# A change to a kernel

A Trainium2 kernel in Tile for eight cores. Each change is traced through the code before it is run; then its result is given, and at the end why.

## The inputs

From the reference program:

~~~python
kernel_name = 'mk_seq_preln_d1_jaxref_r8_923712'
_drawn_inputs = setup_float32
def setup_float32(seed: int=0):
    np.random.seed(seed)
    _w = jnp.asarray
    def _L0_attn_setup():
        import jax, jax.numpy as jnp
        import numpy as np
        D_MODEL = 128
        D_STATE = 16
        D_CONV = 4
        EXPAND = 2
        D_INNER = EXPAND * D_MODEL
        DT_RANK = (D_MODEL + 15) // 16
        BATCH = 2
        SEQLEN = 256
        key = jax.random.key(0)
        ks = jax.random.split(key, 8)
        s = lambda k, shape, scale: jax.random.normal(k, shape, dtype=jnp.float32) * scale
        return {'x': s(ks[0], (BATCH, SEQLEN, D_MODEL), 1.0), 'W_in': s(ks[1], (D_MODEL, 2 * D_INNER), D_MODEL ** (-0.5)), 'conv_w': s(ks[2], (D_INNER, 1, D_CONV), 0.3), 'conv_b': jnp.zeros((D_INNER,), dtype=jnp.float32), 'W_x': s(ks[3], (D_INNER, DT_RANK + 2 * D_STATE), D_INNER ** (-0.5)), 'W_dt': s(ks[4], (DT_RANK, D_INNER), 2.0 * DT_RANK ** (-0.5)), 'b_dt': s(ks[5], (D_INNER,), 0.1), 'A_log': jnp.log(jnp.tile(jnp.arange(1, D_STATE + 1, dtype=jnp.float32), (D_INNER, 1))), 'D': jnp.ones((D_INNER,), dtype=jnp.float32), 'W_out': s(ks[6], (D_INNER, D_MODEL), D_INNER ** (-0.5))}
    _L0_attn_in = _L0_attn_setup()
    def _L0_ffn_setup():
        import jax, jax.numpy as jnp
        import numpy as np
        B, T, C = (4, 256, 128)
        E, FF, TOPK = (8, 256, 2)
        key = jax.random.key(0)
        k1, k2, k3, k4 = jax.random.split(key, 4)
        s_in = 1.0 / np.sqrt(C)
        s_ff = 1.0 / np.sqrt(FF)
        return {'x': jax.random.normal(k1, (B, T, C), dtype=jnp.float32), 'gate_w': jax.random.normal(k2, (E, C), dtype=jnp.float32) * s_in, 'w1': jax.random.normal(k3, (E, FF, C), dtype=jnp.float32) * s_in, 'w2': jax.random.normal(k4, (E, C, FF), dtype=jnp.float32) * s_ff}
    _L0_ffn_in = _L0_ffn_setup()
    _d = {'L0_attn_x': _L0_attn_in['x'], 'L0_attn_W_in': _L0_attn_in['W_in'], 'L0_attn_conv_w': _L0_attn_in['conv_w'], 'L0_attn_conv_b': _L0_attn_in['conv_b'], 'L0_attn_W_x': _L0_attn_in['W_x'], 'L0_attn_W_dt': _L0_attn_in['W_dt'], 'L0_attn_b_dt': _L0_attn_in['b_dt'], 'L0_attn_A_log': _L0_attn_in['A_log'], 'L0_attn_D': _L0_attn_in['D'], 'L0_attn_W_out': _L0_attn_in['W_out'], 'L0_ffn_gate_w': _L0_ffn_in['gate_w'], 'L0_ffn_w1': _L0_ffn_in['w1'], 'L0_ffn_w2': _L0_ffn_in['w2']}
    _x0 = _d['L0_attn_x']
    _d['L0_attn_x'] = jax.random.normal(jax.random.fold_in(jax.random.key(0), 1), (32, 256, 128), dtype=_x0.dtype)
    del _x0
    return _d
def setup_float32(seed=0):
    import zlib
    import numpy as np
    out = dict(_drawn_inputs(seed))
    spreads = {'L0_attn_conv_b': (0.0, 0.1), 'L0_attn_D': (1.0, 0.2)}
    factors = {'L0_attn_b_dt': 3.332}
    for name, (base, spread) in spreads.items():
        noise = np.random.default_rng([zlib.crc32(name.encode()), seed]).standard_normal(out[name].shape)
        drawn = base * np.exp(spread * noise) if base else spread * noise
        out[name] = jnp.asarray(drawn.astype(out[name].dtype))
    for name, factor in factors.items():
        out[name] = (out[name] * factor).astype(out[name].dtype)
    return out
def setup_inputs():
    return {k: jnp.asarray(v).astype(jnp.bfloat16) for k, v in setup_float32(0).items()}
~~~

## The kernel

This version passes the check below.

~~~python
import concourse.bass as bass
import concourse.tile as tile
from concourse import mybir
from contextlib import ExitStack
F32 = mybir.dt.float32
BF = mybir.dt.bfloat16
AF = mybir.ActivationFunctionType
ALU = mybir.AluOpType
ET = mybir.EngineType
PSUM = bass.MemoryType.PSUM
NE = 8
NS = 16
UNITS = [(0, 1), (1, 1), (2, 1), (3, 1)]
def tok(ap, j):
    base = (j // 2) * 256
    return ap[:, base + j % 2:base + 256:2]
def input_shard_spec():
    return {"L0_attn_x": (("core_a", "core_b", "hbm"), None, None)}
def kernel(tc, ins, outs):
    nc = tc.nc
    out = outs[0]
    x_d = ins["L0_attn_x"]
    groups = [list(range(8))]
    nu = len(UNITS)
    with ExitStack() as es:
        cp = es.enter_context(tc.sbuf_pool(name="const", bufs=1))
        hp = es.enter_context(tc.sbuf_pool(name="head", bufs=2))
        wp = es.enter_context(tc.sbuf_pool(name="work", bufs=2))
        dp = es.enter_context(tc.tile_pool(name="dscr", bufs=1, space=bass.MemoryType.DRAM))
        pb = es.enter_context(tc.tile_pool(name="pb", bufs=3, space=PSUM))
        py = es.enter_context(tc.tile_pool(name="py", bufs=2, space=PSUM))
        pm = es.enter_context(tc.tile_pool(name="pm", bufs=3, space=PSUM))
        x_sb = {}
        for u, (s0, ns) in enumerate(UNITS):
            x_sb[u] = cp.tile([128, 2 * ns, 128], BF, name=f"x{u}")
        def load_x(u, eng):
            s0, ns = UNITS[u]
            eng.dma_start(out=x_sb[u][:].rearrange("p (s j) c -> p s (j c)", j=2),
                          in_=x_d[s0:s0 + ns, :, :].rearrange("s (p j) c -> p s (j c)", j=2))
        load_x(0, nc.sync)
        cw1 = cp.tile([1, 1024], BF, name="cw1")
        nc.scalar.dma_start(out=cw1[:], in_=ins["L0_attn_conv_w"][:, :, :].rearrange("d o k -> o (d k)"))
        w_in = cp.tile([128, 512], BF, name="w_in")
        nc.sync.dma_start(out=w_in[:], in_=ins["L0_attn_W_in"][:, :])
        a_log = cp.tile([128, 2, NS], BF, name="a_log")
        nc.scalar.dma_start(out=a_log[:], in_=ins["L0_attn_A_log"][:, :].rearrange("(j p) n -> p j n", p=128))
        smb = cp.tile([6, 128], BF, name="smb")
        w_x = cp.tile([128, 2, 40], BF, name="w_x")
        w_dt = cp.tile([8, 256], BF, name="w_dt")
        load_x(1, nc.sync)
        for i, k in enumerate(["L0_attn_conv_b", "L0_attn_b_dt", "L0_attn_D"]):
            nc.gpsimd.dma_start(out=smb[2 * i:2 * i + 2, :], in_=ins[k][:].rearrange("(j p) -> j p", p=128))
        nc.sync.dma_start(out=w_x[:], in_=ins["L0_attn_W_x"][:, :].rearrange("(j p) n -> p j n", p=128))
        nc.sync.dma_start(out=w_dt[:], in_=ins["L0_attn_W_dt"][:, :])
        load_x(2, nc.sync)
        load_x(3, nc.sync)
        w_out = cp.tile([128, 2, 128], BF, name="w_out")
        gw = cp.tile([8, 128], BF, name="gw")
        w1 = cp.tile([128, NE, 2, 128], BF, name="w1")
        w2 = cp.tile([128, NE, 256], BF, name="w2")
        ones = cp.tile([128, 128], BF, name="ones")
        nc.vector.memset(ones[:], 1.0)
        ident = cp.tile([128, 128], BF, name="ident")
        nc.gpsimd.affine_select(out=ident[:], in_=ones[:], pattern=[[1, 128]], compare_op=ALU.is_equal,
                                fill=0.0, base=0, channel_multiplier=-1)
        mhalf = cp.tile([128, 4], F32, name="mhalf")
        nc.vector.memset(mhalf[:], -0.5)
        eps = cp.tile([128, 1], F32, name="eps")
        nc.vector.memset(eps[:], 1e-5)
        sm = cp.tile([128, 3, 2], F32, name="sm")
        negA = cp.tile([128, 2, NS], F32, name="negA")
        expA = cp.tile([128, 2, NS], F32, name="expA")
        wk = [cp.tile([128, 4, 128], BF, name=f"wk{i}") for i in range(2)]
        dD = cp.tile([128, 2, 128], BF, name="dD")
        wxT = cp.tile([8, 256], BF, name="wxT")
        wxd = cp.tile([128, 2, 256], BF, name="wxd")
        gT = cp.tile([128, 8], BF, name="gT")
        w1T = cp.tile([128, NE, 256], BF, name="w1T")
        w2T = cp.tile([128, NE, 2, 128], BF, name="w2T")
        def warm(n, w=128):
            ps = pm.tile([128, 128], F32, name="ps_w", tag="mm")
            for i in range(n):
                nc.tensor.matmul(ps[:, 0:w], lhsT=ones[:], rhs=ones[:, 0:w], start=True, stop=True)
        S = {}
        for u, (s0, ns) in enumerate(UNITS):
            S[u] = dict(ntt=2 * ns, T=256 * ns, ns=ns, s0=s0, G=2 // ns)
        clk = {"A": 0.0, "V": 0.0, "P": 0.0, "T": 0.0}
        def E(e, dur, dep=0.0):
            clk[e] = max(clk[e], dep) + dur
            return clk[e] + 0.1
        def vec(n, fast=False):
            return 0.068 + n * (0.00052 if fast else 0.00104)
        def act(n, ptr=False):
            return (0.145 if ptr else 0.055) + n * 0.00083
        def pe(n):
            return n * 0.0005
        def act_free(cost):
            if eptr[0] >= NSTEP or gcur[0] < 0:
                return clk["A"] + cost < clk["V"] + (0.6 if gcur[0] < NSTEP else 0.0)
            return eptr[0] - gcur[0] >= 7 and clk["A"] < clk["V"] + 1.0
        def copy(out_, in_, n, dep, force=None):
            if (act_free(act(n) - vec(n)) if force is None else force == "A"):
                nc.scalar.copy(out_, in_)
                return E("A", act(n), dep)
            nc.vector.tensor_copy(out_, in_)
            return E("V", vec(n), dep)
        def ln_stats(u, src, tag, on_act, dep):
            ntt = S[u]["ntt"]
            st = wp.tile([128, ntt, 6], F32, name="st", tag="st" + tag)
            mv = wp.tile([128, ntt, 2], F32, name="mv", tag="mv" + tag)
            for j in range(ntt):
                nc.vector.bn_stats(out=st[:, j, :], in_=src[:, j, :])
            for j in range(ntt):
                nc.vector.bn_aggr(out=mv[:, j, :], in_=st[:, j, :])
            t = E("V", 0.28 * ntt + 0.1, dep)
            rs = wp.tile([128, ntt], F32, name="rstd", tag="rstd" + tag)
            if on_act:
                nc.scalar.activation(out=rs[:], in_=mv[:, :, 1], func=AF.Ln, bias=eps[:])
                nc.scalar.activation(out=rs[:], in_=rs[:], func=AF.Exp, scale=-0.5)
            else:
                nc.vector.tensor_scalar(out=rs[:], in0=mv[:, :, 1], scalar1=1e-5, scalar2=None, op0=ALU.add)
                nc.gpsimd.tensor_tensor(out=rs[:], in0=rs[:], in1=mhalf[:, 0:ntt], op=ALU.pow)
                t = E("P", 1.0, E("V", 0.07))
            return mv, rs, t
        def ln_apply(u, src, dst, mv, rs, dep):
            ntt = S[u]["ntt"]
            for j in range(ntt):
                nc.vector.tensor_scalar(out=dst[:, j, :], in0=src[:, j, :], scalar1=mv[:, j, 0:1],
                                        scalar2=rs[:, j:j + 1], op0=ALU.subtract, op1=ALU.mult)
            return E("V", 0.22 * ntt, dep)
        def head_a(u):
            d = S[u]
            ntt, ns = d["ntt"], d["ns"]
            mv, rs, t = ln_stats(u, x_sb[u], "a", u == 0, 0.0)
            yield t
            xln = hp.tile([128, ntt, 128], BF, name="xln", tag="xln", bufs=2)
            t = ln_apply(u, x_sb[u], xln, mv, rs, t)
            yield t
            xT = hp.tile([128, ns, 260], BF, name=f"xT{u}", bufs=1)
            nc.gpsimd.memset(xT[:, :, 0:4], 0.0)
            ps = pm.tile([128, ns, 256], BF, name="ps_t", tag="mm")
            for j in range(ntt):
                nc.tensor.transpose(ps[:, j // 2, (j % 2) * 128:(j % 2) * 128 + 128], xln[:, j, :], ident[:])
            t = E("T", pe(128 * ntt), t)
            yield t
            nc.vector.tensor_copy(xT[:, :, 4:260].rearrange("p s (q j) -> p s j q", j=2), ps[:].rearrange("p s (j q) -> p s j q", j=2))
            d["xT"] = xT
            yield E("V", vec(256 * ns), t)
        def head_u(u):
            d = S[u]
            ntt, T, ns, xT = d["ntt"], d["T"], d["ns"], d["xT"]
            uu = d["u"] = hp.tile([128, 2, T], BF, name=f"uu{u}", bufs=1)
            for dt in range(2):
                ps = pm.tile([128, T], F32, name="ps_c", tag="mm")
                for k in range(4):
                    nc.tensor.matmul(ps[:].rearrange("p (s t) -> p s t", s=ns), lhsT=wk[dt][:, k, :],
                                     rhs=xT[:, :, 1 + k:257 + k], start=(k == 0), stop=(k == 3))
                t = E("T", pe(4 * T))
                nc.scalar.activation(out=uu[:, dt, :], in_=ps[:], func=AF.Silu, bias=sm[:, 0, dt:dt + 1])
                t = E("A", act(T, True), t)
                yield t
        def head_r(u):
            d = S[u]
            T, ns = d["T"], d["ns"]
            d["rs"] = hp.tile([128, 2, T], BF, name=f"rs{u}", bufs=1)
            for dt in range(2):
                ps = pm.tile([128, T], F32, name="ps_r", tag="mm")
                nc.tensor.matmul(ps[:].rearrange("p (s t) -> p s t", s=ns), lhsT=w_in[:, 256 + dt * 128:384 + dt * 128],
                                 rhs=d["xT"][:, :, 4:260], start=True, stop=True)
                nc.scalar.activation(out=d["rs"][:, dt, :], in_=ps[:], func=AF.Silu)
                t = E("A", act(T), E("T", pe(T)))
                yield 0.0
        def head_x(u):
            d = S[u]
            ntt, T, uu = d["ntt"], d["T"], d["u"]
            psb = pm.tile([128, ntt, NS], F32, name="ps_B", tag="mm")
            for j in range(ntt):
                for dt in range(2):
                    nc.tensor.matmul(psb[:, j, :], lhsT=tok(uu[:, dt, :], j), rhs=w_x[:, dt, 8:24],
                                     start=(dt == 0), stop=(dt == 1))
            t = E("T", 0.08 * ntt)
            ps = pm.tile([NS, T], F32, name="ps_x", tag="mm")
            for dt in range(2):
                nc.tensor.matmul(ps[:], lhsT=w_x[:, dt, 24:40], rhs=uu[:, dt, :], start=(dt == 0), stop=(dt == 1))
            t2 = E("T", pe(2 * T))
            yield t
            bt = d["bt"] = hp.tile([128, ntt, NS], BF, name=f"bt{u}", bufs=1)
            nc.vector.tensor_copy(bt[:], psb[:])
            E("V", 0.12, t)
            d["diag"] = hp.tile([128, ntt, NS, 128], BF, name=f"diag{u}", bufs=1)
            if u > 0:
                pool_q.append((u, diag_all(u, 4)))
            dbc = hp.tile([NS, T], BF, name=f"dbc{u}", bufs=1)
            t = copy(dbc[:], ps[:], T, t2, "V" if u == 0 else None)
            scr = dp.tile([NS, T], BF, name=f"scr{u}")
            nc.sync.dma_start(out=scr[:], in_=dbc[:])
            crep = d["crep"] = hp.tile([128, NS, T], BF, name=f"crep{u}", bufs=1)
            for q in range(4):
                nc.sync.dma_start(out=crep[:, 4 * q:4 * q + 4, :], in_=scr[4 * q:4 * q + 4, :].partition_broadcast(128))
            yield t
        def head_d(u):
            d = S[u]
            T, uu = d["T"], d["u"]
            dl = d["dl_"] = hp.tile([128, 2, T], BF, name=f"dl{u}", bufs=1)
            for dt in range(2):
                ps = pm.tile([128, T], F32, name="ps_d", tag="mm")
                for j in range(2):
                    nc.tensor.matmul(ps[:], lhsT=wxd[:, j, dt * 128:(dt + 1) * 128], rhs=uu[:, j, :], start=(j == 0), stop=(j == 1))
                nc.scalar.activation(out=dl[:, dt, :], in_=ps[:], func=AF.Softplus, bias=sm[:, 1, dt:dt + 1])
                t = E("A", act(T, True), E("T", pe(2 * T)))
                yield t
        def head_e(u):
            d = S[u]
            ntt, T, ns, dl = d["ntt"], d["T"], d["ns"], d["dl_"]
            du = hp.tile([128, 2, T], BF, name="du", tag="du", bufs=1)
            duT = d["duT"] = hp.tile([128, ntt, 256], BF, name=f"duT{u}", bufs=1)
            pst = pm.tile([128, ntt, 256], BF, name="ps_t2", tag="mm")
            for dt in range(2):
                if dt == 1 and u == 0:
                    warm(6)
                nc.vector.tensor_tensor(out=du[:, dt, :], in0=dl[:, dt, :], in1=d["u"][:, dt, :], op=ALU.mult)
                for j in range(ntt):
                    nc.tensor.transpose(pst[:, j, dt * 128:(dt + 1) * 128], tok(du[:, dt, :], j), ident[:])
            for s in range(ns):
                nc.vector.memset(dl[:, :, s * 256:s * 256 + 1], 1e30)
            d["dl"] = dl
            t = E("V", 2 * vec(T, True) + 0.05)
            d["t_dl"] = t
            t = E("T", pe(T * 2), t)
            yield t
            t = copy(duT[:], pst[:], 2 * T, t, "V" if u == 0 else None)
            d["t_duT"] = t
            d["yg"] = hp.tile([128, 2, T], BF, name=f"yg{u}", bufs=1)
            d["ready"] = True
            yield t
        def diag(u, n0, n1):
            d = S[u]
            for j in range(d["ntt"]):
                nc.gpsimd.affine_select(out=d["diag"][:, j, n0:n1, :], in_=d["bt"][:, j, n0:n1, None].to_broadcast([128, n1 - n0, 128]),
                                        pattern=[[0, n1 - n0], [1, 128]], compare_op=ALU.is_equal, fill=0.0, base=0,
                                        channel_multiplier=-1)
                d["t_diag"] = E("P", 0.1 + 0.122 * (n1 - n0))
                if j == d["ntt"] - 1:
                    d["ndiag"] = n1
                yield 0.0
        def diag_all(u, step):
            for n0 in range(0, NS, step):
                yield from diag(u, n0, n0 + step)
        STEPS = []
        for u in range(nu):
            for dt in range(2):
                for n in range(0, NS, S[u]["G"]):
                    STEPS.append((u, dt, n))
        NSTEP = len(STEPS)
        at_, bt_, ht_, yt = {}, {}, {}, {}
        hct = []
        ygq = []
        eptr = [0]
        def emit_exp():
            k = eptr[0]
            u, dt, n = STEPS[k]
            d = S[u]
            T, G = d["T"], d["G"]
            a = wp.tile([128, G, T], F32, name="a", tag="a", bufs=16)
            for i in range(G):
                nc.scalar.activation(out=a[:, i, :], in_=d["dl"][:, dt, :], func=AF.Exp, scale=negA[:, dt, n + i:n + i + 1])
            at_[k] = (a, E("A", G * (0.188 + 0.00083 * T), d["t_dl"]))
            eptr[0] += 1
        def emit_b(g):
            u, dt, n = STEPS[g]
            d = S[u]
            T, G = d["T"], d["G"]
            b = pb.tile([128, 512], F32, name="b", tag="b")
            for i in range(G):
                for j in range(d["ntt"]):
                    nc.tensor.matmul(tok(b[:, i * T:(i + 1) * T], j), lhsT=d["duT"][:, j, dt * 128:(dt + 1) * 128],
                                     rhs=d["diag"][:, j, n + i, :], start=True, stop=True)
            bt_[g] = (b, E("T", 0.25, max(d["t_duT"], d["t_diag"] if d["ndiag"] <= n + G else 0.0)))
        def emit_scan(g):
            h = wp.tile([128, 512], BF, name="h", tag="h", bufs=8)
            print("SC", g, "V %.1f stall a %.1f b %.1f" % (clk["V"], at_[g][1] - clk["V"], bt_[g][1] - clk["V"]), "A %.1f P %.1f T %.1f" % (clk["A"], clk["P"], clk["T"]), "hct", len(hct), "eptr", eptr[0])
            a, ta = at_.pop(g)
            b, tb = bt_.pop(g)
            nc.vector.tensor_tensor_scan(out=h[:], data0=a[:].rearrange("p g t -> p (g t)"), data1=b[:],
                                         initial=0.0, op0=ALU.mult, op1=ALU.add)
            ht_[g] = (h, E("V", 1.12, max(ta, tb)))
        def emit_hc(g):
            u, dt, n = STEPS[g]
            d = S[u]
            hc = wp.tile([128, 512], BF, name="hc", tag="hc", bufs=10)
            h, th = ht_.pop(g)
            if g < NSTEP - 3 and clk["P"] < clk["V"] + PLAG:
                eng = nc.gpsimd
                t = E("P", 1.11, th)
            else:
                eng = nc.vector
                t = E("V", 0.335, th)
            eng.tensor_tensor(out=hc[:], in0=h[:], in1=d["crep"][:, n:n + d["G"], :].rearrange("p g t -> p (g t)"), op=ALU.mult)
            hct.append((g, hc, t))
        def emit_y():
            g, hc, th = hct.pop(0)
            u, dt, n = STEPS[g]
            d = S[u]
            T, G = d["T"], d["G"]
            if n == 0:
                yt[(u, dt)] = py.tile([128, T], F32, name="y", tag="y")
            y = yt[(u, dt)]
            for i in range(G):
                nc.tensor.matmul(y[:], lhsT=ident[:], rhs=hc[:, i * T:(i + 1) * T], start=(n + i == 0), stop=False)
            t = E("T", pe(512), th)
            if n + G == NS:
                nc.tensor.matmul(y[:], lhsT=dD[:, dt, :], rhs=d["u"][:, dt, :], start=False, stop=True)
                t = E("T", pe(T))
                ygq.append((u, dt, t))
        def emit_yg():
            u, dt, t = ygq.pop(0)
            d = S[u]
            nc.vector.tensor_tensor(out=d["yg"][:, dt, :], in0=yt.pop((u, dt))[:], in1=d["rs"][:, dt, :], op=ALU.mult)
            t = E("V", vec(d["T"]), t)
            if dt == 1:
                tasks.append([t, mk_moe(u)])
        def tail_a(u):
            d = S[u]
            ntt, T = d["ntt"], d["T"]
            po = pm.tile([128, ntt, 128], F32, name="ps_o", tag="mm")
            for j in range(ntt):
                for dt in range(2):
                    nc.tensor.matmul(po[:, j, :], lhsT=tok(d["yg"][:, dt, :], j), rhs=w_out[:, dt, :],
                                     start=(dt == 0), stop=(dt == 1))
            t = E("T", pe(256 * ntt))
            yield t
            x1 = d["x1"] = hp.tile([128, ntt, 128], F32, name="x1")
            nc.vector.tensor_tensor(out=x1[:], in0=po[:], in1=x_sb[u][:], op=ALU.add)
            t = E("V", vec(128 * ntt), t)
            mv, rs, t = ln_stats(u, x1, "b", False, t)
            yield t
            xn = hp.tile([128, ntt, 128], BF, name="xn", tag="xln", bufs=2)
            t = ln_apply(u, x1, xn, mv, rs, t)
            yield t
            ps = pm.tile([128, T], BF, name="ps_t3", tag="mm")
            for j in range(ntt):
                nc.tensor.transpose(ps[:, j * 128:(j + 1) * 128], xn[:, j, :], ident[:])
            t = E("T", pe(T), t)
            yield t
            xnT = d["xnT"] = hp.tile([128, T], BF, name="xnT")
            t = copy(xnT[:], ps[:], T, t)
            yield t
            pr = pm.tile([128, ntt, NE], F32, name="ps_g", tag="mm")
            for j in range(ntt):
                nc.tensor.matmul(pr[:, j, :], lhsT=xnT[:, j * 128:(j + 1) * 128], rhs=gT[:], start=True, stop=True)
            d["pr"] = pr
            d["t_pr"] = E("T", 0.06 * ntt, t)
        def router(u):
            d = S[u]
            ntt = d["ntt"]
            sc = wp.tile([128, ntt, NE], F32, name="sc", tag="sc")
            nc.vector.tensor_copy(sc[:], d["pr"][:])
            mx = wp.tile([128, ntt, 8], F32, name="mx", tag="mx")
            rp = wp.tile([128, ntt, 8], F32, name="rp", tag="rp")
            for j in range(ntt):
                nc.vector.max(out=mx[:, j, :], in_=sc[:, j, :])
            ms = wp.tile([128, ntt], F32, name="ms", tag="ms")
            nc.vector.tensor_tensor(out=ms[:], in0=mx[:, :, 0], in1=mx[:, :, 1], op=ALU.add)
            ex = wp.tile([128, ntt, NE], F32, name="ex", tag="ex")
            nc.vector.scalar_tensor_tensor(out=ex[:], in0=ms[:, :, None].to_broadcast([128, ntt, NE]), scalar=-0.5, in1=sc[:],
                                           op0=ALU.mult, op1=ALU.add)
            nc.vector.memset(mx[:, :, 2:8], 3e38)
            d["t_ex"] = E("V", 0.4 + 0.1 * ntt, d["t_pr"])
            for j in range(ntt):
                nc.vector.match_replace(out=rp[:, j, :], in_to_replace=mx[:, j, :], in_values=sc[:, j, :], imm_value=-3e38)
            nc.vector.tensor_tensor(out=rp[:], in0=rp[:], in1=sc[:], op=ALU.not_equal)
            E("V", 0.1 + 0.15 * ntt)
            d.update(ex=ex, rp=rp)
        def gate_act(u):
            d = S[u]
            nc.scalar.activation(out=d["ex"][:], in_=d["ex"][:], func=AF.Tanh)
            d["t_ex"] = E("A", 0.2, d["t_ex"])
        def gate_fin(u):
            d = S[u]
            ex, rp = d["ex"], d["rp"]
            cw = d["cw"] = hp.tile([128, d["ntt"], NE], F32, name="cw")
            nc.vector.tensor_scalar(out=ex[:], in0=ex[:], scalar1=0.5, scalar2=0.5, op0=ALU.mult, op1=ALU.add)
            nc.vector.tensor_tensor(out=cw[:], in0=ex[:], in1=rp[:], op=ALU.mult)
            E("V", 0.25, d["t_ex"])
        def moe(u, free=False):
            d = S[u]
            ntt, T = d["ntt"], d["T"]
            ph, th = (pb, "b") if free else (pm, "mm")
            acc = py.tile([128, ntt, 128], F32, name="acc", tag="y")
            W = 2 if T == 256 else 1
            hs, pe_, ye, tt = {}, {}, {}, {}
            def up(k):
                hk = wp.tile([128, W, 2, T], BF, name="hs", tag="hs", bufs=3)
                for e in range(W * k, W * k + W):
                    hs[e] = hk[:, e - W * k, :, :]
                    for f in range(2):
                        if W == 1 or f == 0:
                            ps = ph.tile([128, W, T], F32, name="ps_h", tag=th)
                        nc.tensor.matmul(ps[:, f % W, :], lhsT=w1T[:, e, f * 128:(f + 1) * 128], rhs=d["xnT"][:], start=True, stop=True)
                        t = E("T", pe(T))
                        if W == 1:
                            nc.scalar.activation(out=hs[e][:, f, :], in_=ps[:, 0, :], func=AF.Silu)
                            tt[k] = E("A", act(T), t)
                    if W == 2:
                        nc.scalar.activation(out=hs[e], in_=ps[:], func=AF.Silu)
                        tt[k] = E("A", act(2 * T), t)
            def down(k):
                pe_[k] = pm.tile([128, ntt, W, 128], F32, name="ps_e", tag="mm")
                for w in range(W):
                    e = W * k + w
                    for j in range(ntt):
                        for f in range(2):
                            nc.tensor.matmul(pe_[k][:, j, w, :], lhsT=hs[e][:, f, j * 128:(j + 1) * 128], rhs=w2T[:, e, f, :],
                                             start=(f == 0), stop=(f == 1))
                    hs.pop(e)
                return E("T", pe(T * 2 * W), tt[k])
            def scale(k, t):
                ye[k] = wp.tile([128, ntt, W, 128], BF, name="ye", tag="ye", bufs=2)
                src = pe_.pop(k)
                if act_free(0.25 * ntt * W - 0.6):
                    for j in range(ntt):
                        for w in range(W):
                            nc.scalar.activation(out=ye[k][:, j, w, :], in_=src[:, j, w, :], func=AF.Copy, scale=d["cw"][:, j, W * k + w:W * k + w + 1])
                    return E("A", 0.25 * ntt * W, t)
                nc.vector.tensor_tensor(out=ye[k][:], in0=src[:], in1=d["cw"][:, :, W * k:W * k + W, None].to_broadcast([128, ntt, W, 128]), op=ALU.mult)
                return E("V", vec(512), t)
            K = NE // W
            up(0)
            router(u)
            gate_act(u)
            up(1)
            t = down(0)
            yield t
            gate_fin(u)
            for k in range(K):
                t = scale(k, t)
                if k + 2 < K:
                    up(k + 2)
                if k + 1 < K:
                    t2 = down(k + 1)
                yield max(t, t2) if k + 1 < K else t
                y_ = ye.pop(k)
                for w in range(W):
                    nc.tensor.matmul(acc[:], lhsT=ident[:], rhs=y_[:, :, w, :], start=(k == 0 and w == 0), stop=(k == K - 1 and w == W - 1))
                E("T", pe(512), t)
                if k + 1 < K:
                    t = t2
            ob = d["ob"] = hp.tile([128, ntt, 128], BF, name="ob")
            t = clk["T"] + 0.1
            yield t
            nc.vector.tensor_tensor(out=ob[:], in0=acc[:], in1=d["x1"][:], op=ALU.add)
            E("V", vec(128 * ntt), t)
        def send(u):
            d = S[u]
            ntt, ns, s0 = d["ntt"], d["ns"], d["s0"]
            ev = cp.tile([128, 8, ntt * 128], BF, name=f"ev{u}")
            ob = d["ob"]
            with tc.collective(replica_groups=groups, shared_outs=[ev[:]], sems=1) as cc:
                (rv,) = cc.sems
                cc.remote_dma_broadcast_einops(ev[:], ob[:].rearrange("p j c -> p (j c)"), remote_sem=rv, repeat="R p f -> S p R f")
                cc.wait_inc(rv, 16, acquire=[ev[:]])
            ov = out[:, :, :].rearrange("(r s) l c -> r s l c", r=8)
            for s in range(ns):
                nc.sync.dma_start(out=ov[:, s0 + s, :, :].rearrange("r (p j) c -> p r (j c)", j=2),
                                  in_=ev[:, :, s * 256:(s + 1) * 256])
        def setup_a():
            nc.scalar.preload_act_table_set("natural_log_exp_and_others")
        def setup_b():
            nc.scalar.activation(out=expA[:], in_=a_log[:], func=AF.Exp)
            nc.scalar.preload_act_table(AF.Silu)
        def setup_k():
            for dt in range(2):
                pc = pm.tile([128, 128, 4], F32, name="ps_cw", tag="mm")
                nc.tensor.matmul(pc[:].rearrange("p d k -> p (d k)"), lhsT=ones[0:1, :], rhs=cw1[:, dt * 512:(dt + 1) * 512], start=True, stop=True)
                nc.vector.tensor_tensor(out=wk[dt][:], in0=pc[:].rearrange("p d k -> p k d"), in1=w_in[:, None, dt * 128:(dt + 1) * 128].to_broadcast([128, 4, 128]), op=ALU.mult)
                yield 0.0
        def setup_s():
            pg = pm.tile([128, 6], BF, name="ps_sm", tag="mm")
            nc.tensor.transpose(pg[:], smb[:], ident[0:6, 0:6])
            nc.vector.tensor_copy(sm[:].rearrange("p i j -> p (i j)"), pg[:])
        def setup_x():
            pg = pm.tile([8, 256], BF, name="ps_wx", tag="mm")
            for j in range(2):
                nc.tensor.transpose(pg[:, j * 128:(j + 1) * 128], w_x[:, j, 0:8], ident[:])
            nc.vector.tensor_copy(wxT[:], pg[:])
            yield 0.0
            px = pm.tile([128, 2, 256], F32, name="ps_wxd", tag="mm")
            for j in range(2):
                nc.tensor.matmul(px[:, j, :], lhsT=wxT[:, j * 128:(j + 1) * 128], rhs=w_dt[:], start=True, stop=True)
            nc.vector.tensor_copy(wxd[:], px[:])
            yield 0.0
        def setup_c():
            nc.sync.dma_start(out=w_out[:], in_=ins["L0_attn_W_out"][:, :].rearrange("(j p) c -> p j c", p=128))
            nc.sync.dma_start(out=gw[:], in_=ins["L0_ffn_gate_w"][:, :])
            nc.sync.dma_start(out=w1[:], in_=ins["L0_ffn_w1"][:, :, :].rearrange("e (j p) c -> p e j c", p=128))
            nc.sync.dma_start(out=w2[:], in_=ins["L0_ffn_w2"][:, :, :].rearrange("e c f -> c e f"))
        def setup_w():
            pg = pm.tile([128, 8], BF, name="ps_gt", tag="mm")
            nc.tensor.transpose(pg[:], gw[:], ident[0:8, 0:8])
            nc.scalar.copy(gT[:], pg[:])
            E("A", 0.2)
            yield 0.0
            for q in range(4):
                ps = pm.tile([128, 2, 256], BF, name="ps_w1", tag="mm")
                for i in range(2):
                    for f in range(2):
                        nc.tensor.transpose(ps[:, i, f * 128:(f + 1) * 128], w1[:, 2 * q + i, f, :], ident[:])
                t = copy(w1T[:, 2 * q:2 * q + 2, :], ps[:], 512, E("T", pe(512)))
                yield t
            for q in range(4):
                ps = pm.tile([128, 2, 2, 128], BF, name="ps_w2", tag="mm")
                for i in range(2):
                    for f in range(2):
                        nc.tensor.transpose(ps[:, i, f, :], w2[:, 2 * q + i, f * 128:(f + 1) * 128], ident[:])
                t = copy(w2T[:, 2 * q:2 * q + 2, :, :], ps[:], 512, E("T", pe(512)))
                yield t
        def run(gn):
            for _ in gn:
                pass
        def table(*_):
            E("A", 1.283)
        def tail_warm(n):
            if gcur[0] >= NSTEP:
                warm(n)
        def mk_moe(u):
            last = u == nu - 1
            yield from tail_a(u)
            while not done_w:
                yield "wait"
            yield ("burst", 8)
            if u < nu - 2:
                nc.scalar.preload_act_table(AF.Silu)
                table()
            yield from moe(u, last)
            if u < nu - 2:
                table()
            yield "end"
            send(u)
        done_w = []
        def mk_first():
            setup_c()
            yield ("burst", B1)
            table()
            yield from head_r(0)
            yield from head_u(1)
            hx = head_x(1)
            yield next(hx)
            yield from head_r(1)
            table()
            yield from hx
            yield from head_d(1)
            table()
            yield "end"
            yield from head_e(1)
            sw = setup_w()
            yield next(sw)
            for v in (2, 3):
                if "xT" not in S[v]:
                    yield from head_a(v)
            yield ("burst", B2)
            table()
            for v in (2, 3):
                yield from head_u(v)
                hx = head_x(v)
                yield next(hx)
                yield from head_r(v)
                if v == 3:
                    table()
                yield from hx
            yield from head_d(2)
            yield from head_d(3)
            table()
            yield "end"
            yield from head_e(2)
            yield from head_e(3)
            for t in sw:
                yield "wait"
            done_w.append(1)
        PLAG = 1.5
        B1, B2 = 5, 4
        burst = [None]
        silu_set = [False]
        gcur = [-1]
        tasks = []
        pool_q = []
        def advance(task):
            r = next(task[1], "done")
            if r == "done":
                tasks.remove(task)
                return False
            print("DBG", gcur[0], eptr[0], {k: round(v, 1) for k, v in clk.items()}, task[1].__name__, r, [x.gi_frame.f_lineno for x in [task[1].gi_yieldfrom] if x is not None and x.gi_frame])
            if r == "wait":
                task[0] = 0.0
                return False
            if r == "end":
                burst[0] = None
                r = 0.0
            if isinstance(r, tuple):
                task.append(r[1])
                r = 0.0
            task[0] = r
            return True
        def pump(task, now):
            while True:
                if len(task) > 2:
                    if burst[0] is None and (eptr[0] == NSTEP or eptr[0] - gcur[0] >= task[2] or "dl" not in S[STEPS[eptr[0]][0]]):
                        burst[0] = task
                        task.pop()
                    else:
                        return
                if task[0] > now:
                    return
                if not advance(task):
                    return
        def can_exp():
            return eptr[0] < NSTEP and "dl" in S[STEPS[eptr[0]][0]]
        with tc.manual_schedule(engines={ET.Activation, ET.PE, ET.DVE, ET.Pool}):
            warm(24)
            setup_a()
            ha = head_a(0)
            next(ha)
            setup_b()
            sk = setup_k()
            next(ha)
            next(sk)
            warm(8)
            next(ha)
            next(ha)
            run(sk)
            run(ha)
            setup_s()
            warm(4)
            h1 = head_a(1)
            hu = head_u(0)
            next(hu)
            next(h1)
            next(hu)
            sx = setup_x()
            next(sx)
            next(h1)
            run(sx)
            run(h1)
            run(hu)
            run(head_x(0))
            run(diag(0, 0, 2))
            warm(8)
            nc.vector.tensor_scalar(out=negA[:], in0=expA[:], scalar1=-1.0, scalar2=None, op0=ALU.mult)
            for dt in range(2):
                nc.vector.tensor_scalar(out=dD[:, dt, :], in0=ident[:], scalar1=sm[:, 2, dt:dt + 1], scalar2=None, op0=ALU.mult)
            run(head_d(0))
            warm(4)
            nc.scalar.preload_act_table(AF.Exp)
            run(head_e(0))
            warm(4)
            run(diag(0, 2, 4))
            for e in clk:
                clk[e] = 0.0
            S[0].update(t_dl=0.0, t_duT=0.0, t_diag=0.0, ndiag=4)
            pool_q.append((0, (x for n0 in range(4, 16, 2) for x in diag(0, n0, n0 + 2))))
            tasks.append([1.2, mk_first()])
            bptr = 0
            g = 0
            while g < NSTEP or ht_ or hct or ygq:
                gcur[0] = g
                now = clk["V"]
                if burst[0] is None:
                    while can_exp() and eptr[0] - g < 15 and (clk["A"] < now + 1.2 or eptr[0] <= g + 1):
                        emit_exp()
                if eptr[0] == NSTEP and not silu_set[0]:
                    silu_set[0] = True
                    nc.scalar.preload_act_table(AF.Silu)
                    table()
                for task in list(tasks):
                    pump(task, now)
                while pool_q and clk["P"] < now + 0.6:
                    if next(pool_q[0][1], "done") == "done":
                        pool_q.pop(0)
                while bptr < min(g + 3, NSTEP):
                    u, dt, n = STEPS[bptr]
                    if bptr > g and not S[u].get("ready"):
                        break
                    while not S[u].get("ready"):
                        cand = [t for t in tasks if len(t) == 2 or burst[0] is None]
                        task = min(cand, key=lambda t: t[0])
                        if len(task) > 2:
                            burst[0] = task
                            task.pop()
                        if not advance(task):
                            task[0] = max(t[0] for t in tasks) + 1e-3
                    while S[u].get("ndiag", 0) < n + S[u]["G"]:
                        if next(pool_q[0][1], "done") == "done":
                            pool_q.pop(0)
                    emit_b(bptr)
                    bptr += 1
                if g < NSTEP:
                    while eptr[0] <= g:
                        emit_exp()
                    emit_scan(g)
                    if g - 1 >= 0:
                        emit_hc(g - 1)
                elif g - 1 in ht_:
                    emit_hc(g - 1)
                now = clk["V"]
                while hct and (hct[0][2] + 0.3 <= now or g >= NSTEP or len(hct) > 7):
                    emit_y()
                while ygq and (ygq[0][2] <= now or g >= NSTEP):
                    emit_yg()
                g += 1
            gcur[0] = NSTEP
            while tasks:
                task = min(tasks, key=lambda t: t[0])
                if len(task) > 2:
                    if burst[0] is None or burst[0] is task:
                        burst[0] = task
                        task.pop()
                    else:
                        task[0] = min(t[0] for t in tasks if t is not task) + 1e-3
                        continue
                advance(task)
~~~

## The check

Each version is built for the chip and then run in the instruction-level simulator with its race detector on. The run must end, and the outputs must be finite and agree with the reference within bounds. A version can fail by a data race, a semaphore race, a deadlock, NaN or inf, wrong values, a read of memory that it has not written, or a refusal by the build. The simulator fills memory that was never written with NaN and refuses most reads of bytes that still belong to an earlier tile. Tile gives a tile its slot at its first write; tiles of one tag take their slots in the order in which the code first writes them, while other ready work may be reordered; a deadlock over slots is found when the kernel is built.

## Change 1, to the kernel above

~~~diff
--- before.py
+++ after.py
@@ -157,8 +157,8 @@
                                      rhs=xT[:, :, 1 + k:257 + k], start=(k == 0), stop=(k == 3))
                 t = E("T", pe(4 * T))
                 nc.scalar.activation(out=uu[:, dt, :], in_=ps[:], func=AF.Silu, bias=sm[:, 0, dt:dt + 1])
-                t = E("A", act(T, True), t)
-                yield t
+                d["t_u"] = E("A", act(T, True), t)
+                yield clk["A"] - 0.8
         def head_r(u):
             d = S[u]
             T, ns = d["T"], d["ns"]
@@ -169,10 +169,11 @@
                                  rhs=d["xT"][:, :, 4:260], start=True, stop=True)
                 nc.scalar.activation(out=d["rs"][:, dt, :], in_=ps[:], func=AF.Silu)
                 t = E("A", act(T), E("T", pe(T)))
-                yield 0.0
+                yield clk["A"] - 0.8
         def head_x(u):
             d = S[u]
             ntt, T, uu = d["ntt"], d["T"], d["u"]
+            yield d["t_u"]
             psb = pm.tile([128, ntt, NS], F32, name="ps_B", tag="mm")
             for j in range(ntt):
                 for dt in range(2):
@@ -201,17 +202,19 @@
         def head_d(u):
             d = S[u]
             T, uu = d["T"], d["u"]
+            yield d["t_u"]
             dl = d["dl_"] = hp.tile([128, 2, T], BF, name=f"dl{u}", bufs=1)
             for dt in range(2):
                 ps = pm.tile([128, T], F32, name="ps_d", tag="mm")
                 for j in range(2):
                     nc.tensor.matmul(ps[:], lhsT=wxd[:, j, dt * 128:(dt + 1) * 128], rhs=uu[:, j, :], start=(j == 0), stop=(j == 1))
                 nc.scalar.activation(out=dl[:, dt, :], in_=ps[:], func=AF.Softplus, bias=sm[:, 1, dt:dt + 1])
-                t = E("A", act(T, True), E("T", pe(2 * T)))
-                yield t
+                t = d["t_dl"] = E("A", act(T, True), E("T", pe(2 * T)))
+                yield clk["A"] - 0.8
         def head_e(u):
             d = S[u]
             ntt, T, ns, dl = d["ntt"], d["T"], d["ns"], d["dl_"]
+            yield d["t_dl"]
             du = hp.tile([128, 2, T], BF, name="du", tag="du", bufs=1)
             duT = d["duT"] = hp.tile([128, ntt, 256], BF, name=f"duT{u}", bufs=1)
             pst = pm.tile([128, ntt, 256], BF, name="ps_t2", tag="mm")
@@ -258,6 +261,9 @@
         eptr = [0]
         def emit_exp():
             k = eptr[0]
+            if burst[0] is not None and not silu_set[0]:
+                table()
+                table()
             u, dt, n = STEPS[k]
             d = S[u]
             T, G = d["T"], d["G"]
@@ -278,7 +284,7 @@
             bt_[g] = (b, E("T", 0.25, max(d["t_duT"], d["t_diag"] if d["ndiag"] <= n + G else 0.0)))
         def emit_scan(g):
             h = wp.tile([128, 512], BF, name="h", tag="h", bufs=8)
-            print("SC", g, "V %.1f stall a %.1f b %.1f" % (clk["V"], at_[g][1] - clk["V"], bt_[g][1] - clk["V"]), "A %.1f P %.1f T %.1f" % (clk["A"], clk["P"], clk["T"]), "hct", len(hct), "eptr", eptr[0])
+            print("SC", g, "V %.1f stall a %.1f b %.1f" % (clk["V"], at_[g][1] - clk["V"], bt_[g][1] - clk["V"]), "A %.1f P %.1f T %.1f" % (clk["A"], clk["P"], clk["T"]), "hct", len(hct), "eptr", eptr[0], "B" if burst[0] else "-")
             a, ta = at_.pop(g)
             b, tb = bt_.pop(g)
             nc.vector.tensor_tensor_scan(out=h[:], data0=a[:].rearrange("p g t -> p (g t)"), data1=b[:],
@@ -543,14 +549,12 @@
             table()
             yield from head_r(0)
             yield from head_u(1)
-            hx = head_x(1)
-            yield next(hx)
             yield from head_r(1)
             table()
-            yield from hx
             yield from head_d(1)
             table()
             yield "end"
+            yield from head_x(1)
             yield from head_e(1)
             sw = setup_w()
             yield next(sw)
@@ -561,23 +565,21 @@
             table()
             for v in (2, 3):
                 yield from head_u(v)
-                hx = head_x(v)
-                yield next(hx)
                 yield from head_r(v)
-                if v == 3:
-                    table()
-                yield from hx
+            table()
             yield from head_d(2)
             yield from head_d(3)
             table()
             yield "end"
+            yield from head_x(2)
             yield from head_e(2)
+            yield from head_x(3)
             yield from head_e(3)
             for t in sw:
                 yield "wait"
             done_w.append(1)
         PLAG = 1.5
-        B1, B2 = 5, 4
+        B1, B2 = 7, 8
         burst = [None]
         silu_set = [False]
         gcur = [-1]
~~~

### Trace

1. The diff, hunk by hunk.
   - `head_u`: stores `d["t_u"]` and yields `clk["A"] - 0.8`. PSUM tag `mm` and `uu` are untouched.
   - `head_r`: yields `clk["A"] - 0.8` instead of 0.0.
   - `head_x`: opens with `yield d["t_u"]`. It touches `mm` (`psb`, `ps`), `bt`, `diag`, `dbc`, `scr`, `crep`.
   - `head_d`: opens with `yield d["t_u"]` and stores `d["t_dl"]`.
   - `head_e`: opens with `yield d["t_dl"]`.
   - `emit_exp`: two `table()` calls while a burst is held. The print in `emit_scan` changes.
   - `mk_first`: `head_x(1..3)` moves behind `head_d` and `yield "end"`. `B1, B2` become 7, 8.
   There is no new tile, shape, operand or DMA.

2. New names. `d["t_u"]` is written in `head_u` before each of its yields. `head_x` and `head_d` read it for u=0 after `run(hu)`, and for units 1..3 after `yield from head_u`. `d["t_dl"]` is written in `head_d`, and every `head_e(u)` follows `head_d(u)`. `burst` and `silu_set` are assigned in `kernel` before the schedule block calls `emit_exp`; `table` only moves `clk["A"]`. No lookup fails.

3. Do the extra yields break a counted `next`? The prologue counts steps on `head_a`, `head_u`, `setup_k` and `setup_x` only. `head_x(0)`, `head_d(0)` and `head_e(0)` go through `run`, which drains them. The two `yield next(hx)` lines are gone, so the new first yield swallows nothing.

4. Does moving `head_x` expose an early read? `emit_b` needs `diag`, `duT` and `ndiag`; `emit_hc` needs `crep`; exps need `dl`. `d["ready"] = True` is set at the end of `head_e(u)`, and the order is `head_x(1)`, `head_e(1)`, then `head_x(2)`, `head_e(2)`, `head_x(3)`, `head_e(3)`. So `bt`, `diag`, `crep` and the `pool_q` entry all exist before `ready`. The loop `while S[u].get("ndiag", 0) < n + S[u]["G"]` finds a queue whose head is the right unit, because appends still run 1, 2, 3. The path dbc → scr → crep is traced through tiles, so a later `crep` merely makes `hc` wait.

5. Can the Python control stall? At g=16 with unit 1 not ready, `bptr == g` enters the forced loop. `mk_first` either has `len(task) == 2`, with or without the burst, or may take the burst when `burst[0] is None`. `B1` or `B2` cannot block for ever, because `"dl" not in S[...]` holds once eptr reaches 16 or 32. `mk_moe(0)` returning "wait" is pushed past the largest time, so `mk_first` gets the next turn.

6. Work slots. With G=2 there are 64 steps. `a` has 16 slots and exps keep `eptr[0] - g < 15`; forced exps only occur at `eptr <= g`. `b` has 3 slots for at most g, g+1, g+2. `h` and `hc` follow unchanged rules.

7. PSUM tag `mm`, 3 slots. `head_x` holds `psb` and `ps` across a yield. `mk_moe(0)` can hold `pr` while waiting for `done_w`. That is three. If `tail_a(1)` asks for `po` in the same window, the Tensor queue waits for the copy of `psb`. `mk_first` stands first in `tasks`, so that copy is written before `x1(1)` on the Vector queue, and the b tiles for the next scan are already issued. No cycle closes. `setup_w` writes and copies each tile between yields, so one free slot suffices even with two `pr` tiles held.

8. `x1` in `hp`, 2 slots. `x1(0)` is last read by the `ob` add of `moe(0)`, on the Vector queue. `tail_a(2)` writes `x1(2)` on the same queue. If the code emits that write before `moe(0)` reaches `ob`, the queue waits on its own later instruction and the build deadlocks. `x1(1)` and `x1(3)` have the same tie. Does the later `head_x` push `moe(0)` too far?

9. Approximate clocks: a scan step is 1.12 to 1.4 on V, an exp step 0.80 on A. Burst 1 starts near g=7 (eptr 14) and ends near g=13; unit 1 is ready around g=16. `head_a(2)` and `head_a(3)` cost about five iterations each, so burst 2 starts near g=27. There eptr is already about 32, so `B2` hardly matters. Unit 2 is forced ready by g=32.

10. After that `head_x(3)` and `head_e(3)` take about four iterations, and `sw` takes eight "wait" turns, giving `done_w` near g=45. The earlier version is about two to three steps sooner. With a lead near 8, `moe(0)` starts at once. It needs about seven iterations, since its `router`, `scale` and silu work also lengthens each iteration, so `ob` lands near g=52.

11. On the other side, hc(47) is written at g=48 and its y matmul comes near g=50. `emit_yg` for (2,1) then spawns `mk_moe(2)` near g=51, with `po` at 52 and `x1(2)` near 53. `mk_moe(0)` precedes it in `tasks`, so a tie goes the right way. The margin is about one step on an estimate of that size, so this closes only narrowly.

12. The second tie: `moe(1)` can start when eptr is 64, near g=59. `mk_moe(3)` is spawned at g=64 and needs two advances to reach `x1(3)`, while the final loop always picks the smallest time. `moe(1)` may have a few yields left. This phase is governed by eptr reaching 64, which moves little with the change. The order cannot be proved from hand clocks.

13. Values: the arithmetic, start/stop flags and Activation functions are the same; what moves is the emission order and, where the modelled clocks choose it (`copy`, `emit_hc`, `scale`), possibly the engine. Cross-engine dependencies remain Tile's, with `manual_schedule` naming four engines. No race, unwritten read or illegal operand was found.

14. Weighing: data order holds on every printed path. The one possible fault found is a slot deadlock on `x1`, if `moe(0)` or `moe(1)` slips behind the tail two units later. The riskiest moved access is `x1(2)`, placed after `ob` of `moe(0)` by the task order of `for task in list(tasks)`. The forecast is a pass, with deadlock as the clear alternative.

Verdict before the run: it passes the check (chance of passing: 60 in 100).

### Result

The version deadlocked.

~~~text
concourse.bass_interp.DeadlockException: Deadlock detected!
Tile x1_1624 (needed by I-1625, InstTensorTensor from kernel.py::339) is waiting for a slot of tag 'x1' (without tag= or offset=, a tile's tag is its name) of pool 'head' (bufs=2); all of that tag's slots are held by x1_1214, x1_779.
Tile b_1654 (needed by I-1655, InstMatmult from kernel.py::282) is waiting for a slot of tag 'b' (without tag= or offset=, a tile's tag is its name) of pool 'pb' (bufs=3); all of that tag's slots are held by b_1584, b_1610, b_1635.
If the tiles on a line above must be live at the same time, raise bufs= for their tag or give some of them another tag.
Core 0, ins I-1628, InstBNStats from kernel.py::112 deadlocked waiting for instruction I-1625, InstTensorTensor from kernel.py::339 to complete in instruction I-1628
Core 0, ins I-1629, InstBNStats from kernel.py::112 deadlocked waiting for instruction I-1625, InstTensorTensor from kernel.py::339 to complete in instruction I-1629
Core 0, ins I-1629, InstBNStats from kernel.py::112 deadlocked waiting for instruction I-1628, InstBNStats from kernel.py::112 to start in instruction I-1629
Core 0, ins I-1630, InstBNStatsAggregate from kernel.py::114 deadlocked waiting for instruction I-1628, InstBNStats from kernel.py::112 to complete in instruction I-1630
Core 0, ins I-1630, InstBNStatsAggregate from kernel.py::114 deadlocked waiting for instruction I-1629, InstBNStats from kernel.py::112 to start in instruction I-1630
Core 0, ins I-1631, InstBNStatsAggregate from kernel.py::114 deadlocked waiting for instruction I-1630, InstBNStatsAggregate from kernel.py::114 to start in instruction I-1631
Core 0, ins I-1633, InstTensorScalarPtr from kernel.py::121 deadlocked waiting for instruction I-1631, InstBNStatsAggregate from kernel.py::114 to complete in instruction I-1633
[cut]
~~~

## Trying a fix

Step 8 found it: x1_1624, needed by the add I-1625, is the third tile for two slots, held by x1_779 and x1_1214. The b_1654 wait is likely secondary. Tiles kept while `mk_moe` waits for its burst, `xnT` and `pr` included, need storage for all four units.

~~~diff
--- before.py
+++ after.py
@@ -336,5 +336,5 @@
             t = E("T", pe(256 * ntt))
             yield t
-            x1 = d["x1"] = hp.tile([128, ntt, 128], F32, name="x1")
+            x1 = d["x1"] = hp.tile([128, ntt, 128], F32, name="x1", bufs=4)
             nc.vector.tensor_tensor(out=x1[:], in0=po[:], in1=x_sb[u][:], op=ALU.add)
             t = E("V", vec(128 * ntt), t)
@@ -349,5 +349,5 @@
             t = E("T", pe(T), t)
             yield t
-            xnT = d["xnT"] = hp.tile([128, T], BF, name="xnT")
+            xnT = d["xnT"] = hp.tile([128, T], BF, name="xnT", bufs=4)
             t = copy(xnT[:], ps[:], T, t)
             yield t
@@ -355,11 +355,13 @@
             for j in range(ntt):
                 nc.tensor.matmul(pr[:, j, :], lhsT=xnT[:, j * 128:(j + 1) * 128], rhs=gT[:], start=True, stop=True)
-            d["pr"] = pr
-            d["t_pr"] = E("T", 0.06 * ntt, t)
+            t = E("T", 0.06 * ntt, t)
+            yield t
+            sc = d["sc"] = wp.tile([128, ntt, NE], F32, name="sc", tag="sc", bufs=4)
+            nc.vector.tensor_copy(sc[:], pr[:])
+            d["t_pr"] = E("V", 0.1, t)
         def router(u):
             d = S[u]
             ntt = d["ntt"]
-            sc = wp.tile([128, ntt, NE], F32, name="sc", tag="sc")
-            nc.vector.tensor_copy(sc[:], d["pr"][:])
+            sc = d["sc"]
             mx = wp.tile([128, ntt, 8], F32, name="mx", tag="mx")
             rp = wp.tile([128, ntt, 8], F32, name="rp", tag="rp")
~~~

Four slots for `x1`, `xnT` and `sc` let every unit's tail be written before an older `moe` ends, and the early copy of `pr` frees its `mm` bank. The added SBUF is about 3.2 KiB per partition on an estimated 181, within 208. The extra yield shifts the emission order slightly; a hidden tie on `mm` or `y` remains the main risk. Chance of passing: 84 in 100.

The patched version passed the check.

The message shows that `x1` needed more slots than two in this order, and the pass agrees; the version was not run on a chip. The added SBUF is 3,200 bytes per partition: 2,048 for `x1`, 1,024 for `xnT` and 128 for `sc`, which is 3.1 KiB and not 3.2. The patch cures the deadlock and leaves change 1 whole, at the price of SBUF and an earlier Vector copy. The hunks for `xnT` and `pr` were not run alone, so the cause's "need storage for all four units" is unproven: the run shows that four slots suffice. `cw` and `ob` keep two slots and rest on the order of the bursts.

## Why change 1 failed

The deciding rule is that a tile waits while its tag's slots are held. Under `tc.manual_schedule` with `ET.DVE` listed, Vector work keeps the code's order, so a write emitted ahead of the read that frees its slot never starts. Here the add that writes `x1` of unit 2 was emitted ahead of the `ob` add of unit 0, the last read of `x1_779`. Before the change only the modelled clocks, the wait for `done_w` and the gate `("burst", 8)` put `ob` of unit 0 first.

On a chip. The build stops while the instructions are being ordered, so no program exists and nothing reaches a chip.

The trace in hindsight. Step 8 stated the exact cycle; steps 10 and 11 closed it on hand clocks. Step 10 says "With a lead near 8, `moe(0)` starts at once". That was not computed and sits badly with step 9, which has eptr about 32 and unit 2 forced ready by g=32, a lead near zero.

With exps of 0.80 against iterations of 1.12 to 1.4, the lead grows by about 0.40 to 0.75 per iteration. That gives roughly 5 to 10 by g=45, so the gate `eptr[0] - gcur[0] >= task[2]` could still hold `moe(0)`.

Step 11's task-order argument settles only an equal turn, not a later `moe(0)`. A margin of "about one step" on such estimates closes nothing. The claim in step 10 that the earlier version is "about two to three steps sooner" was also unsupported, as was "moves little with the change" in step 12. Step 14 repeats the task-order argument as if it placed `x1(2)` after `ob` of `moe(0)`, which it does not.

The second tie of step 12, `x1(3)` against `moe(1)`, is absent from the patched version, because the tag has four slots for the four units.

To carry over. When a change delays work in a manually scheduled kernel, check for each rotating tag whether the last read of the oldest tile is still emitted before the next write on the same queue. Where the two are on different queues, check that nothing the read needs is queued behind the write. If only estimated clocks and a gate such as `("burst", 8)` decide that order, treat the slot deadlock as open.
